# A change to a kernel

A Trainium2 kernel in raw Bass. Each change is traced through the code before it is run; then its result is given, and at the end why.

## The inputs

From the reference program:

~~~python
kernel_name = 'mk_decoder_preln_d2_seqx_r4_7b8302'
~~~

The reference program's inputs, by name, type and shape:

~~~text
x: float32 [4, 1024, 256]
ctx_1024: float32 [4, 77, 256]
L0_attn_rms_weight: float32 [256]
L0_attn_W_in: float32 [256, 832]
L0_attn_gate_bias: float32 [256]
L0_attn_W_out: float32 [256, 256]
L0_xattn_Wq: float32 [256, 8, 128]
L0_xattn_Wkv: float32 [256, 8, 256]
L0_xattn_Wproj: float32 [8, 128, 256]
L0_xattn_b_proj: float32 [256]
L0_ffn_gate_w: float32 [16, 256]
L0_ffn_expert_bias: float32 [16]
L0_ffn_w_gate: float32 [16, 256, 256]
L0_ffn_w_up: float32 [16, 256, 256]
L0_ffn_w_down: float32 [16, 256, 256]
L0_ffn_shared_gate_w: float32 [256, 256]
L0_ffn_shared_up_w: float32 [256, 256]
L0_ffn_shared_down_w: float32 [256, 256]
L1_attn_Wqk: float32 [256, 512]
L1_attn_bqk: float32 [512]
L1_attn_Wv: float32 [256, 256]
L1_attn_bv: float32 [256]
L1_attn_Wn: float32 [256, 16]
L1_attn_bn: float32 [16]
L1_attn_Wo: float32 [256, 256]
L1_attn_bo: float32 [256]
L1_xattn_Wq: float32 [256, 256]
L1_xattn_bq: float32 [256]
L1_xattn_Aq: float32 [16, 256]
L1_xattn_Bq: float32 [256, 16]
L1_xattn_Wf: float32 [512, 256]
L1_xattn_bf: float32 [512]
L1_xattn_Af: float32 [16, 256]
L1_xattn_Bf: float32 [512, 16]
L1_xattn_Wp: float32 [256, 256]
L1_xattn_bp: float32 [256]
L1_xattn_Ap: float32 [16, 256]
L1_xattn_Bp: float32 [256, 16]
L1_ffn_W_base: float32 [256, 256]
L1_ffn_b_base: float32 [256]
L1_ffn_Wd1: float32 [8, 256, 64]
L1_ffn_bd1: float32 [8, 64]
L1_ffn_Wd2: float32 [8, 64, 256]
L1_ffn_bd2: float32 [8, 256]
L1_ffn_Wa_down: float32 [8, 256, 64]
L1_ffn_ba_down: float32 [8, 64]
L1_ffn_Wa_up: float32 [8, 64, 256]
L1_ffn_ba_up: float32 [8, 256]
~~~

## The kernel

This version passes the check below. Parts that the changes do not touch are left out, as marked.

~~~python
from contextlib import ExitStack
import concourse.bass as bass
from concourse import mybir
ALU = mybir.AluOpType
ACT = mybir.ActivationFunctionType
F32 = mybir.dt.float32
F32R = mybir.dt.float32r
AX_X = mybir.AxisListType.X
P = 128
B, S, D = 4, 1024, 256
TOK = B * S
NT = TOK // P
KD = D // P
CH = 512
NC = TOK // CH
TPC = CH // P
EPS = 1e-5
def after(eng, sem, t, depth, per=1):
    if isinstance(t, int) and t < depth:
        return
    eng.wait_ge(sem, (t - depth + 1) * per)
def pipeline(eng, n, unroll, lags, step, per=None, ahead=False):
    most = max(lag[0] if isinstance(lag, tuple) else lag for lag in lags)
    head = -(-(most + 2) // unroll) * unroll
    tail = (n - head) % unroll + (unroll if ahead else 0)
    def at(i, off, whole):
        for lag in lags:
            item = off - (lag[0] if isinstance(lag, tuple) else lag)
            if whole or 0 <= item < n:
                more = () if per is None else (i * (unroll // per) + item // per,)
                step(i * unroll + item, item % unroll, lag, *more)
    for t in range(min(head, n + most)):
        at(0, t, False)
    if n - tail > head:
        with eng.Fori(0, (n - tail - head) // unroll) as i:
            for u in range(unroll):
                at(i, head + u, True)
    for t in range(max(head, n - tail), n + most):
        at(0, t, False)
class Core:
    def __init__(self, nc, ctx):
        self.nc, self.ctx = nc, ctx
# ... lines 43 to 51 left out
    def sb(self, name, shape, dt=F32, ctx=None):
        return (ctx or self.ctx).enter_context(self.nc.sbuf_tensor(name, shape, dt))
    def ps(self, name, shape, ctx):
        return ctx.enter_context(self.nc.psum_tensor(name, shape, F32))
    def sem(self, name):
        self.branch_sems.append(self.nc.alloc_semaphore(name=name))
        return self.branch_sems[-1]
# ... lines 59 to 67 left out
def load_and_constants(core, x_in):
    nc = core.nc
    loaded, made, done = core.sem("x_loaded"), core.sem("zeroed"), core.sem("ident_made")
# ... lines 71 to 89 left out
def row_stats(core, tag, rms=False, weights=(), loads=(), zeros=(), ones=(), scaled=None):
    nc, x, st, mean, rstd = core.nc, core.x, core.stats, core.mean, core.rstd
    with ExitStack() as ctx:
        tmp = core.sb(f"{tag}_tmp", [P, 6, NT], ctx=ctx)
        stats_in, dve, rooted = core.sem(f"{tag}_stats"), core.sem(f"{tag}_dve"), core.sem(f"{tag}_sqrt")
        var_ready = core.sem(f"{tag}_var")
        gap, var, std, r1, r2 = (tmp[:, j, :] for j in range(5))
        w_in = [core.sem(f"{tag}_stage_w{n}_in") for n in range(len(weights))]
        w_high, w_low, in_, filled, w_scaled = (
            core.sem(f"{tag}_stage_{q}") for q in ("whigh", "wlow", "in", "filled", "wscaled"))
        with nc.Block() as block:
# ... lines 101 to 109 left out
            def _(pool):
# ... lines 111 to 114 left out
                for n, (raw, _, high, low) in enumerate(weights):
                    pool.wait_ge(w_high, n + 1)
                    nc.gpsimd.tensor_tensor(low, raw, high.bitcast(F32), ALU.subtract).then_inc(w_low, 1)
# ... lines 118 to 122 left out
            def _(v):
                links = [0]
                def link(ins):
                    links[0] += 1
                    ins.then_inc(dve, 1)
                    v.wait_ge(dve, links[0])
# ... lines 129 to 140 left out
                nc.vector.tensor_scalar(r2, var, EPS, None, ALU.add).then_inc(var_ready, 1)
# ... lines 142 to 145 left out
                if rms:
# ... lines 147 to 150 left out
                    nc.vector.tensor_scalar(r2, var, 1e-6, None, ALU.add).then_inc(var_ready, 1)
# ... lines 152 to 155 left out
            def _(a):
                for arrived, (raw, _, high, _) in zip(w_in, weights):
                    a.wait_ge(arrived, 16)
                    if scaled is not None and arrived is w_in[0]:
                        a.wait_ge(in_, 16 * len(loads))
                        for k in range(KD):
                            nc.scalar.activation(raw[:, k], raw[:, k], ACT.Copy, scale=scaled[:, k:k + 1]).then_inc(w_scaled, 1)
                        a.wait_ge(w_scaled, KD)
                    nc.scalar.activation(high, raw, ACT.Copy).then_inc(w_high, 1)
# ... lines 165 to 167 left out
class Norm:
    def __init__(self, core, tag, ctx, turned_banks, whole=False, resident=None):
        self.core = core
# ... lines 171 to 177 left out
        self.s_whole = core.sem(f"{tag}_xwhole") if whole else None
        self.normed, self.turn, self.high, self.low = (
            core.sem(f"{tag}_{n}") for n in ("normed", "turned", "xhigh", "xlow"))
# ... lines 181 to 184 left out
    def normalise(self, v, c, s):
        core, nc = self.core, self.core.nc
# ... lines 187 to 200 left out
    def take(self, a, c, s):
# ... lines 202 to 204 left out
        if self.whole is not None:
            nc.scalar.activation(self.whole[:, s], source, ACT.Copy).then_inc(self.s_whole, 1)
            a.wait_ge(self.s_whole, c + 1)
            source = self.whole[:, s]
        nc.scalar.activation(self.hi(c, s), source, ACT.Copy).then_inc(self.high, 1)
    def take_low(self, v, c, s):
        v.wait_ge(self.high, c + 1)
        source = self.turned[:, 0:KD, :] if self.whole is None else self.whole[:, s]
        self.core.nc.vector.tensor_tensor(self.lo(c, s), source, self.hi(c, s).bitcast(F32),
                                          ALU.subtract).then_inc(self.low, 1)
def experts(core, moe_w, gate_w, expert_bias):
# ... lines 216 to 218 left out
    with ExitStack() as ctx:
# ... lines 220 to 228 left out
        hh = core.sb("moe_hh", [P, 2, 2, CH], F32R, ctx)
        hl = core.sb("moe_hl", [P, 2, 2, CH], F32R, ctx)
        gu = core.ps("moe_gu", [P, 2, 2, CH], ctx)
        y = core.ps("moe_y", [P, 2, TPC, D], ctx)
        s_raw, s_wh, s_wl = core.sem("moe_raw_in"), core.sem("moe_whigh"), core.sem("moe_wlow")
        s_gu, s_silu, s_h, s_hh, s_hl, s_y, s_acc = (
            core.sem(f"moe_{n}") for n in ("gu", "silu", "h", "hhigh", "hlow", "y", "acc"))
        n = NE * NC
        with nc.Block() as block:
# ... lines 238 to 245 left out
            def _(pool):
                def low(t, u, lag):
                    pool.wait_ge(s_wh, t + 1)
                    nc.gpsimd.tensor_tensor(wl[:, 1 - u], raw[:], wh[:, 1 - u].bitcast(F32), ALU.subtract).then_inc(s_wl, 1)
                pipeline(pool, NE - 1, 2, [0], low)
            @block.scalar
            def _(a):
                def weights_high(e, u):
                    a.wait_ge(s_raw, e * 16)
                    after(a, s_y, e, 2, NC)
                    nc.scalar.activation(wh[:, u], raw[:], ACT.Copy).then_inc(s_wh, 1)
                def step(t, u, e, more=True):
# ... lines 258 to 261 left out
                    for ib in range(2):
                        a.wait_ge(s_h, 2 * t + ib + 1)
                        after(a, s_y, t, 2)
                        nc.scalar.activation(hh[:, u % 2, ib], h[:, ib], ACT.Copy).then_inc(s_hh, 1)
# ... lines 266 to 275 left out
            def _(v):
                def step(t, u, lag, e):
                    if lag == 0:
                        for ib in range(2):
# ... lines 280 to 282 left out
                            nc.vector.tensor_tensor(h[:, ib], act_g[:, ib], gu[:, ib, 1, :], ALU.mult).then_inc(s_h, 1)
                        for ib in range(2):
                            v.wait_ge(s_hh, 2 * t + ib + 1)
                            nc.vector.tensor_tensor(hl[:, u % 2, ib], h[:, ib], hh[:, u % 2, ib].bitcast(F32),
                                                    ALU.subtract).then_inc(s_hl, 1)
                    else:
# ... lines 289 to 291 left out
                        for j in range(TPC):
                            tile = c * TPC + j
                            w = comb[:].rearrange("p e t -> p (e t)")[:, bass.ds(e * NT + tile, 1)]
                            ins = nc.vector.scalar_tensor_tensor(out=x[:, tile, :], in0=y[:, u % 2, j, :], scalar=w,
                                                                 in1=x[:, tile, :], op0=ALU.mult, op1=ALU.add)
# ... lines 297 to 299 left out
            def _(pe):
                def step(t, u, lag, e):
# ... lines 302 to 316 left out
                    else:
                        pe.wait_ge(s_hl, 2 * t + 2)
                        after(pe, s_acc, t, 2)
                        for j in range(TPC):
                            for ib in range(2):
                                ins = mm3(nc, y[:, u % 2, j, :],
                                          [r[:, u % 2, ib, j * P:(j + 1) * P] for r in (hh, hl)],
# ... lines 324 to 337 left out
def route(core, gate_w, expert_bias, XH, XL, comb, first_expert):
    nc, x = core.nc, core.x
    E, K_TOP, ROUTE_SCALE = 16, 8, 2.826
    with ExitStack() as ctx:
        gw = core.sb("moe_gw", [P, KD, E], ctx=ctx)
        gwh, gwl = (core.sb(f"moe_gw{n}", [P, KD, E], F32R, ctx) for n in "hl")
# ... lines 344 to 354 left out
        s_gates, s_gcopy, s_rows, s_score, dve, s_top = (
            core.sem(f"moe_{q}") for q in ("gates", "gcopy", "grows", "score", "rdve", "top"))
        with nc.Block() as block:
            @block.tensor
            def _(pe):
                def step(c, u, lag):
                    if lag == 0:
                        after(pe, norm.low, c, 2)
                        norm.turned = turned[:, u]
                        norm.transpose(pe, c, u)
                    else:
                        pe.wait_ge(norm.low, c + 1)
# ... lines 367 to 371 left out
                pipeline(pe, NC, 2, [0, 1], step)
# ... lines 373 to 375 left out
                ins.then_inc(s_rows, 1)
            @block.scalar
            def _(a):
                def step(c, u, lag):
                    if lag == 0:
                        norm.turned = turned[:, u]
                        norm.take(a, c, u)
                    else:
                        a.wait_ge(s_gates, c + 1)
                        nc.scalar.activation(gT[:, bass.ds(c * CH, CH)], gates[0:E, u, :], ACT.Copy).then_inc(s_gcopy, 1)
                pipeline(a, NC, 2, [0, 1], step)
                a.wait_ge(s_rows, 1)
                nc.scalar.activation(score[:], rows[:], ACT.Sigmoid).then_inc(s_score, 1)
            @block.vector
            def _(v):
                def step(c, u, lag):
                    if lag == 0:
                        norm.normalise(v, c, u)
# ... lines 394 to 396 left out
                pipeline(v, NC, 2, [0, 1], step)
                v.wait_ge(s_score, 1)
                nc.vector.tensor_tensor(sel[:], score[:], bias[:].unsqueeze(1).to_broadcast([P, NT, E]),
                                        ALU.add).then_inc(dve, 1)
# ... lines 401 to 409 left out
                nc.vector.tensor_tensor(score[:], left[:], score[:], ALU.mult).then_inc(dve, 1)
                v.wait_ge(dve, 3)
                nc.vector.tensor_reduce(total[:], score[:], AX_X, ALU.add).then_inc(dve, 1)
# ... lines 413 to 415 left out
                nc.vector.tensor_scalar(total[:], total[:], ROUTE_SCALE, None, ALU.mult).then_inc(dve, 1)
                v.wait_ge(dve, 6)
                nc.vector.tensor_tensor(comb[:, 0:E, :], score[:].rearrange("p t e -> p e t"),
                                        total[:].unsqueeze(1).to_broadcast([P, E, NT]), ALU.mult).then_inc(dve, 1)
                nc.vector.memset(comb[:, E:E + 1, :], 1.0).then_inc(dve, 1)
                v.wait_ge(dve, 8)
def picked_adapter(core, w, out):
    nc, x = core.nc, core.x
    E, H = 8, 64
    EB = E // 2
    SEQ_CH = S // CH
    with ExitStack() as ctx:
        XH = core.sb("ffn_xh", [P, KD, TOK], F32R, ctx)
        XL = core.sb("ffn_xl", [P, KD, TOK], F32R, ctx)
        bd1 = core.sb("ffn_bd1", [P, EB], ctx=ctx)
# ... lines 431 to 434 left out
        wau = core.sb("ffn_wau", [H + 1, E, D], ctx=ctx)
        bad = core.sb("ffn_bad", [H, E], ctx=ctx)
        first = core.sb("ffn_first", [P, E], ctx=ctx)
        base_row = core.sb("ffn_base_row", [H + 1, D], ctx=ctx)
        ones = core.sb("ffn_ones", [P, P], ctx=ctx)
        with ExitStack() as inner:
            w1 = [core.sb(f"ffn_w1{q}", [P, KD, E * H], F32R, inner) for q in "hl"]
            w2 = [core.sb(f"ffn_w2{q}", [P, E, D], F32R, inner) for q in "hl"]
            with ExitStack() as staging:
                raw1 = core.sb("ffn_raw1", [P, KD, E * H], ctx=staging)
                raw2 = core.sb("ffn_raw2", [P, E, D], ctx=staging)
                row_stats(core, "ffn", weights=[(raw1[:], w["Wd1"], w1[0][:], w1[1][:]), (raw2[:], w["Wd2"], w2[0][:], w2[1][:])],
                          loads=[(bd1[:], w["bd1"]), (bd2[:], w["bd2"]), (w_base[:], w["W_base"]), (wad[:], w["Wa_down"]),
                                 (wau[0:H], w["Wa_up"]), (wau[H:H + 1], w["ba_up"]), (bad[:], w["ba_down"]),
                                 (first[:], w["first"].partition_broadcast(P))],
                          zeros=[base_row[0:H]], ones=[ones[:]])
            h = core.sb("ffn_h", [P, 2, CH], ctx=inner)
            hh = core.sb("ffn_hh", [P, 2, EB, CH], F32R, inner)
            hl = core.sb("ffn_hl", [P, 2, EB, CH], F32R, inner)
# ... lines 454 to 460 left out
            s_hp, s_relu, s_hh, s_hl, s_rp, s_gap, s_sq, s_bp, s_bx, s_row = (
                core.sem(f"ffn_{q}") for q in ("hp", "relu", "hhigh", "hlow", "rp", "gap", "sq", "bp", "bx", "row"))
            NR = E * KD
            banks = [rp[:, 0, :], rp[:, 1, :], hp[:, 0, :], hp[:, 1, :]]
            with nc.Block() as block:
                @block.sync
                def _(sp):
                    sp.dma_start(base_row[H:H + 1], w["b_base"].rearrange("(o n) -> o n", o=1)).then_inc(s_row, 16)
                    sp.wait_ge(s_row, 16)
                @block.tensor
                def _(pe):
# ... lines 472 to 474 left out
                    def rebuild(c, u):
                        pe.wait_ge(norm.low, c + 1)
                        for q in range(EB):
                            m = c * EB + q
# ... lines 479 to 490 left out
                                                       w_base[:, k, :], start=(k == 0), stop=(k == KD - 1))
                        ins.then_inc(s_bp, 1)
                        for e in range(E):
                            pe.wait_ge(s_hl, c * EB + e // 2 + 1)
                            for k in range(KD):
                                n = e * KD + k
                                m = c * NR + n
                                if n in (2, 3):
                                    pe.wait_ge(s_relu, c * EB + n + 1)
                                elif not (isinstance(c, int) and m < 2):
                                    pe.wait_ge(s_gap, m - 3)
                                mm3(nc, banks[n % 4], [v[:, e, k * P:(k + 1) * P] for v in w2],
                                    (hh[:, u, e // 2, :], hl[:, u, e // 2, :]), start=True, stop=True).then_inc(s_rp, 1)
                    turn(0, 0)
                    def turn_then(c, u):
                        turn(c + 1, 1 - u)
                        rebuild(c, u)
                    turn_then(0, 0)
                    turn_then(1, 1)
                    with pe.Fori(1, NC // 2 - 1) as i:
                        turn_then(i * 2, 0)
                        turn_then(i * 2 + 1, 1)
                    turn_then(NC - 2, 0)
                    rebuild(NC - 1, 1)
# ... lines 515 to 527 stand in the diff
                            nc.scalar.activation(h[:, q % 2], hp[:, q % 2, :], ACT.Relu, bias=bd1[:, q:q + 1]).then_inc(s_relu, 1)
# ... lines 529 to 555 stand in the diff
                            ins = nc.vector.tensor_tensor(x[:, t, :], x[:, t, :], bp[:, j, :], ALU.add)
                        ins.then_inc(s_bx, 1)
                        for e in range(E):
                            for k in range(KD):
                                m = c * NR + e * KD + k
                                v.wait_ge(s_rp, m + 1)
                                if not (isinstance(c, int) and m < 2):
                                    v.wait_ge(s_sq, m - 1)
# ... lines 564 to 570 stand in the diff
        usel = core.sb("ffn_usel", [H + 1, B, D], ctx=ctx)
        dbias = core.sb("ffn_dbias", [H, B], ctx=ctx)
        bprod = core.sb("ffn_bprod", [H, B, E], ctx=ctx)
        dh, dl = (core.sb(f"ffn_d{q}", [P, B, KD, H], F32R, ctx) for q in "hl")
        uh, ul = (core.sb(f"ffn_u{q}", [H + 1, B, D], F32R, ctx) for q in "hl")
        a_ = core.sb("ffn_a", [H, 2, CH], ctx=ctx)
        ah = core.sb("ffn_ah", [H + 1, 2, CH], F32R, ctx)
        al = core.sb("ffn_al", [H + 1, 2, CH], F32R, ctx)
# ... lines 579 to 586 stand in the diff
        with nc.Block() as block:
            @block.tensor
            def _(pe):
                pe.wait_ge(s_sum, 2)
                nc.tensor.matmul(tp[:], ones[:], pick[:, 3].rearrange("p b e -> p (b e)"), start=True, stop=True).then_inc(s_tot, 1)
                pe.wait_ge(s_low, 1)
                for c in range(NC + 1):
                    if c < NC:
                        after(pe, s_a, c, 2)
                        for k in range(KD):
                            ins = mm3(nc, ap[:, c % 2, :], (dh[:, c // SEQ_CH, k, :], dl[:, c // SEQ_CH, k, :]),
                                      (XH[:, k, c * CH:(c + 1) * CH], XL[:, k, c * CH:(c + 1) * CH]),
                                      start=(k == 0), stop=(k == KD - 1))
                        ins.then_inc(s_ap, 1)
                    if c:
# ... lines 602 to 609 stand in the diff
                                      (uh[:, d // SEQ_CH, :], ul[:, d // SEQ_CH, :]), start=True, stop=True)
                        ins.then_inc(s_op, 1)
            @block.gpsimd
# ... lines 613 to 624 stand in the diff
                    nc.scalar.activation(a_[:, c % 2], ap[:, c % 2, :], ACT.Relu, bias=dbias[:, c // SEQ_CH:c // SEQ_CH + 1]).then_inc(s_a, 1)
# ... lines 626 to 631 stand in the diff
                def link(ins):
                    links[0] += 1
                    ins.then_inc(dve, 1)
                    v.wait_ge(dve, links[0])
                lv = loss[:].rearrange("p (b c) e k -> p b c e k", c=SEQ_CH)
                link(nc.vector.tensor_tensor(pick[:, 0], lv[:, :, 0, :, 0], lv[:, :, 0, :, 1], ALU.add))
                nc.vector.tensor_tensor(pick[:, 1], lv[:, :, 1, :, 0], lv[:, :, 1, :, 1], ALU.add).then_inc(s_sum, 1)
                v.wait_ge(s_sum, 1)
                nc.vector.tensor_tensor(pick[:, 3], pick[:, 0], pick[:, 1], ALU.add).then_inc(s_sum, 1)
                v.wait_ge(s_tot, 1)
                link(nc.vector.tensor_scalar(total, tp[:].rearrange("p (b e) -> p b e", e=E), -1.0, None, ALU.mult))
                link(nc.vector.tensor_reduce(best[:, 0], total, AX_X, ALU.max))
                link(nc.vector.tensor_tensor(cand, total, best[:, 0].unsqueeze(2).to_broadcast([P, B, E]), ALU.is_equal))
                link(nc.vector.tensor_tensor(cand, cand, first[:].unsqueeze(1).to_broadcast([P, B, E]), ALU.mult))
                link(nc.vector.tensor_reduce(best[:, 1], cand, AX_X, ALU.max))
                link(nc.vector.tensor_tensor(hot, cand, best[:, 1].unsqueeze(2).to_broadcast([P, B, E]), ALU.is_equal))
                link(nc.vector.tensor_tensor(bprod[:], hot[0:H], bad[:].unsqueeze(1).to_broadcast([H, B, E]), ALU.mult))
                nc.vector.tensor_reduce(dbias[:], bprod[:], AX_X, ALU.add).then_inc(dve, 1)
                links[0] += 1
                for e in range(E):
                    for b in range(B):
                        if e == 0:
                            ins = nc.vector.tensor_scalar(dsel[:, b], wad[:, :, e, :], hot[:, b, e:e + 1], None, ALU.mult)
                        else:
# ... lines 656 to 683 stand in the diff
                        xv = x[:, d * TPC:(d + 1) * TPC, :]
                        nc.vector.tensor_tensor(xv, xv, op[:, d % 2], ALU.add).then_inc(s_x, 1)
            @block.sync
            def _(sp):
                for c in range(NC):
                    sp.wait_ge(s_x, c + 1)
                    sp.dma_start(out_v[:, c * TPC:(c + 1) * TPC, :], x[:, c * TPC:(c + 1) * TPC, :]).then_inc(s_out, 16)
                sp.wait_ge(s_out, 16 * NC)
def soft_attention(core, w):
    nc, x = core.nc, core.x
    H, E, L = 8, 128, w["ctxT"].shape[-1] // B
    HL = H * L
    HB = 4
    J = -(-(HL + 1) // P)
    SCALE = E ** -0.5
    with ExitStack() as ctx:
        ah, al = (core.sb(f"xa_a{q}", [P, KD, B, HL], F32R, ctx) for q in "hl")
        vw = core.sb("xa_vw", [P, B, J, D], ctx=ctx)
        with ExitStack() as inner:
            ctxT = core.sb("xa_ctxT", [P, KD, B * L], ctx=inner)
            wk, wv = (core.sb(f"xa_{q}", [P, KD, H, E], ctx=inner) for q in ("wk", "wv"))
            wqT, wproj = (core.sb(f"xa_{q}", [P, H, D], ctx=inner) for q in ("wqT", "wproj"))
            kvT = core.sb("xa_kvT", [P, 2, H, B * L], ctx=inner)
            row_stats(core, "xa", loads=[(ctxT[:], w["ctxT"]), (wk[:], w["Wk"]), (wqT[:], w["WqT"]), (wv[:], w["Wv"]),
# ... lines 708 to 712 left out
            s_kv, s_kvc, s_ap, s_ah, s_al, s_vp, s_vs, s_pack, s_row = (
                core.sem(f"xa_{q}") for q in ("kv", "kvcopy", "ap", "ahigh", "alow", "vp", "vs", "pack", "biasrow"))
# ... lines 715 to 722 left out
            s_packs = (s_pack, core.sem("xa_pack_odd"))
            sent = [sum(1 for q in parts if q[0] <= hd and q[0] % 2 == hd % 2) for hd in range(H)]
            with nc.Block() as block:
# ... lines 726 to 747 left out
                def _(a):
                    for m in range(2 * H):
                        a.wait_ge(s_kv, m + 1)
                        nc.scalar.activation(kvT[:, m // H, m % H, :], kv[:, m % 2, 0:B * L], ACT.Copy).then_inc(s_kvc, 1)
                    for m in range(2 * H):
                        a.wait_ge(s_ap, m + 1)
                        nc.scalar.activation(ah[:, m % 2, :, (m // 2) * L:(m // 2 + 1) * L],
                                             ap[:, m % 2, 0:B * L].rearrange("p (b l) -> p b l", b=B), ACT.Copy).then_inc(s_ah, 1)
                @block.vector
                def _(v):
                    for m in range(2 * H):
                        v.wait_ge(s_ah, m + 1)
                        part = (slice(None), m % 2, slice(None), slice((m // 2) * L, (m // 2 + 1) * L))
                        nc.vector.tensor_tensor(al[part], ap[:, m % 2, 0:B * L].rearrange("p (b l) -> p b l", b=B),
                                                ah[part].bitcast(F32), ALU.subtract).then_inc(s_al, 1)
# ... lines 763 to 786 left out
        s_counted = core.sem("xa_counted")
        s_s, s_top, s_sub, s_exp, s_sum, s_inv, s_pn, s_pt, s_ptc, s_o, s_x, s_pad = (
            core.sem(f"xa_{q}") for q in ("scores", "top", "sub", "exp", "sum", "inv", "pn", "pt", "ptcopy", "o", "x", "pad"))
# ... lines 790 to 794 left out
        with nc.Block() as block:
            @block.tensor
            def _(pe):
                norm.turned = sp_[:, 1]
                norm.transpose(pe, 0, 0)
                def step(t, u, lag, c):
                    if lag == 0:
                        j, cs = u % TPC, u // TPC
                        if j == 0:
                            pe.wait_ge(norm.low, c + 1)
                        if j == 3:
                            if isinstance(c, int) and c == NC - 1:
                                pe.wait_ge(s_sub, 4 * c + 1)
                            else:
                                pe.wait_ge(norm.low, c + 2)
# ... lines 810 to 842 left out
                pipeline(pe, NT, 2 * TPC, [0, 2, 3], step, per=TPC, ahead=True)
            @block.scalar
            def _(a):
                norm.turned = sp_[:, 1]
                norm.take(a, 0, 0)
                def step(t, u, lag, c):
                    if lag == 0:
# ... lines 850 to 852 left out
                        if j == 1 and not (isinstance(c, int) and c == NC - 1):
# ... lines 854 to 856 left out
                            norm.take(a, c + 1, 1 - cs)
                    else:
                        a.wait_ge(s_pt, t + 1)
                        after(a, s_o, t, 2)
                        nc.scalar.activation(pt[:, u % 2], pp[:].rearrange("p g n -> p (g n)")[:, 0:J * P], ACT.Copy).then_inc(s_ptc, 1)
                pipeline(a, NT, 2 * TPC, [2, 0], step, per=TPC, ahead=True)
            @block.gpsimd
            def _(pool):
                nc.gpsimd.memset(pn[:, :, HL:HL + 1], 1.0).then_inc(s_pad, 1)
                nc.gpsimd.memset(pn[:, :, HL + 1:], 0.0).then_inc(s_pad, 1)
                def step(t, u, lag):
                    pool.wait_ge(s_inv, t + 1)
                    after(pool, s_pt, t, NS)
                    nc.gpsimd.tensor_tensor(pn[:, u % NS, 0:HL].rearrange("p (h l) -> p h l", l=L),
                                            e[:, u % NS].rearrange("p (h l) -> p h l", l=L),
                                            inv[:, u % NS].unsqueeze(2).to_broadcast([P, H, L]), ALU.mult).then_inc(s_pn, 1)
                pipeline(pool, NT, NS, [0], step)
            @block.vector
            def _(v):
                norm.normalise(v, 0, 0)
                norm.turned = sp_[:, 1]
                norm.take_low(v, 0, 0)
                def step(t, u, lag, c):
                    j, cs = u % TPC, u // TPC
                    if lag == 0:
                        last = isinstance(c, int) and c == NC - 1
                        if j == 0 and not last:
                            norm.normalise(v, c + 1, 1 - cs)
                        v.wait_ge(s_s, t + 1)
                        after(v, s_sum, t, NS)
# ... lines 887 to 890 left out
                        nc.vector.tensor_tensor(e[:, u % NS].rearrange("p (g h l) -> p g h l", h=HB, l=L), s_view(tiles[u]),
                                                top[:, u % NS].rearrange("p (g h) -> p g h", h=HB).unsqueeze(3).to_broadcast([P, 2, HB, L]),
                                                ALU.subtract).then_inc(s_sub, 1)
# ... lines 894 to 896 left out
                    elif lag == 1:
                        v.wait_ge(s_exp, t + 1)
                        nc.vector.tensor_reduce(total[:, u % NS], e[:, u % NS].rearrange("p (h l) -> p h l", l=L),
                                                AX_X, ALU.add).then_inc(s_sum, 1)
                        v.wait_ge(s_sum, t + 1)
                        nc.vector.reciprocal(inv[:, u % NS], total[:, u % NS]).then_inc(s_inv, 1)
                    else:
                        v.wait_ge(s_o, t + 1)
                        nc.vector.tensor_tensor(x[:, t, :], op[:, u % 2, 0:D], x[:, t, :], ALU.add).then_inc(s_x, 1)
# ... lines 906 to 909 left out
def gated_chunks(core, w):
# ... lines 911 to 917 left out
    with ExitStack() as ctx:
# ... lines 919 to 923 left out
        woh, wol = (core.sb(f"gc_wo{n}", [P, KD, D], F32R, ctx) for n in "hl")
        head_row = core.sb("gc_head_row", [NH, KD, P], ctx=ctx)
        with ExitStack() as inner:
            wih, wil = (core.sb(f"gc_wi{n}", [P, KD, PROJ * P], F32R, inner) for n in "hl")
# ... lines 928 to 944 left out
            s_rows, s_xup, s_gp, s_kp, s_xp, s_qp, s_zp, s_g, s_z, s_q, s_vx, s_vk, s_cut, s_rx, s_rk, s_ck, s_prod, s_lse, s_lcopy = (
                core.sem(f"gc_{n}") for n in ("rows", "xup", "gp", "kp", "xp", "qp", "zp", "g", "z", "q", "vx", "vk", "cut",
# ... lines 947 to 949 left out
            with nc.Block() as block:
                @block.tensor
                def _(pe):
# ... lines 953 to 957 left out
                    def step(c, u, lag):
# ... lines 959 to 962 left out
                        elif lag == 1:
                            pe.wait_ge(norm.low, c + 1)
# ... lines 965 to 977 left out
                        else:
                            pe.wait_ge(s_prod, c + 1)
                            after(pe, s_lcopy, c, 1)
                            if isinstance(c, int):
                                pe.wait_ge(norm.low, min(c + 3, NC))
                            else:
                                pe.wait_ge(norm.low, c + 3)
# ... lines 985 to 991 left out
                def _(a):
                    def step(c, u, lag):
# ... lines 994 to 996 left out
                        else:
# ... lines 998 to 1004 left out
                            nc.scalar.activation(q[:, cols(c)], kq[:, 1, :], ACT.Copy).then_inc(s_q, 1)
# ... lines 1006 to 1009 left out
                def _(pool):
                    def step(c, u, lag):
# ... lines 1012 to 1014 left out
                        nc.gpsimd.tensor_tensor(prod[:, u], rk[:], q[:, cols(c)].unsqueeze(1).to_broadcast([P, KD, CH]),
                                                ALU.mult).then_inc(s_prod, 1)
                    pipeline(pool, NC, 2, [0], step)
                @block.vector
                def _(v):
                    nc.vector.tensor_scalar(onep[:], core.rstd_ln[:], 1.0, None, ALU.add).then_inc(s_rows, 1)
                    nc.vector.scalar_tensor_tensor(out=mr[:], in0=core.mean[:], scalar=-1.0, in1=core.rstd_ln[:],
                                                   op0=ALU.mult, op1=ALU.mult).then_inc(s_rows, 1)
                    v.wait_ge(s_rows, 2)
                    def step(c, u, lag):
                        if lag == 0:
                            norm.normalise(v, c, u)
                            v.wait_ge(norm.normed, c + 1)
                            for j in range(TPC):
                                t = c * TPC + j
                                nc.vector.tensor_scalar(x[:, t, :], x[:, t, :], onep[:, bass.ds(t, 1)], mr[:, bass.ds(t, 1)],
                                                        ALU.mult, ALU.add).then_inc(s_xup, 1)
                            norm.take_low(v, c, u)
                        elif lag == 1:
# ... lines 1034 to 1037 left out
                            nc.vector.scalar_tensor_tensor(out=vk[:], in0=g[:], scalar=1.0,
                                                           in1=kq[:, 0, :].unsqueeze(1).to_broadcast([P, KD, CH]),
                                                           op0=ALU.subtract, op1=ALU.mult).then_inc(s_vk, 1)
                            v.wait_ge(s_xp, c + 1)
                            nc.vector.scalar_tensor_tensor(out=vx[:], in0=g[:], scalar=1.0, in1=xp[:],
                                                           op0=ALU.subtract, op1=ALU.mult).then_inc(s_vx, 1)
# ... lines 1044 to 1049 left out
                            nc.vector.tensor_tensor_scan(rk[:].rearrange("p k n -> p (k n)"), g[:].rearrange("p k n -> p (k n)"),
                                                         vk[:].rearrange("p k n -> p (k n)"), 0.0, ALU.mult, ALU.subtract).then_inc(s_rk, 1)
# ... lines 1052 to 1065 left out
        with ExitStack() as inner:
            xpre = core.sb("gc_xpre", [P, B, KD, P], ctx=inner)
            bp = core.ps("gc_bp", [P, B * KD, P], inner)
            s_kb, s_xpre, s_bp, s_xb, s_mask = (core.sem(f"gc_{n}") for n in ("kb", "xpre", "bp", "xb", "mask"))
            with nc.Block() as block:
                @block.vector
                def _(v):
                    heads = core.head_of[:].unsqueeze(2).to_broadcast([P, HB, NCK])
                    for b in range(B):
                        for k in range(KD):
                            first_rows = run_x[:, k, b * S:(b + 1) * S].rearrange("p (n s) -> p n s", s=SCAN)[:, :, 0]
                            nc.vector.tensor_tensor(xpre[:, b, k].rearrange("p (h n) -> p h n", h=HB),
                                                    first_rows.unsqueeze(1).to_broadcast([P, HB, NCK]), heads, ALU.mult).then_inc(s_xpre, 1)
                    for b in range(B):
                        for k in range(KD):
                            nc.vector.tensor_tensor(kb[:, b, k].rearrange("p (h n) -> p h n", h=HB),
                                                    ck[:, k, b * NCK:(b + 1) * NCK].unsqueeze(1).to_broadcast([P, HB, NCK]),
                                                    heads, ALU.mult).then_inc(s_kb, 1)
# ... lines 1084 to 1091 left out
                def _(a):
                    a.wait_ge(s_bp, 1)
                    nc.scalar.activation(xb[:].rearrange("p b k n -> p (b k) n"), bp[:], ACT.Copy).then_inc(s_xb, 1)
# ... lines 1095 to 1113 left out
        s_counted = core.sem("gb_counted")
# ... lines 1115 to 1118 left out
        (s_qs, s_s, s_mk, s_m1, s_top, s_sub, s_exp, s_t1, s_sum, s_inv, s_wn, s_wnl, s_wt, s_wtc, s_xc, s_r, s_o, s_y1, s_y2,
         s_y, s_yh, s_yl, s_out, s_x) = (core.sem(f"gb_{n}") for n in (
# ... lines 1121 to 1124 left out
        with nc.Block() as block:
            @block.gpsimd
            def _(pool):
                def step(c, u, lag):
# ... lines 1129 to 1131 left out
                    else:
                        pool.wait_ge(s_inv, c + 1)
                        after(pool, s_wt, c, 2)
                        nc.gpsimd.tensor_tensor(heads(wn[:, u, :, 0:NW]), heads(wt[:, u, :, 0:NW]),
                                                inv[:, u].unsqueeze(3).to_broadcast([P, TPC, NH, NCK]), ALU.mult).then_inc(s_wn, 1)
# ... lines 1137 to 1178 left out
            def _(a):
                def step(c, u, lag, b):
# ... lines 1181 to 1183 left out
                    elif lag[1] == "weights":
                        if u == 0:
                            after(a, s_o, c, 1)
                            nc.scalar.activation(xcur[:].rearrange("p k n -> p (k n)"),
                                                 xb[:].rearrange("p b k n -> p (b k n)")[:, bass.ds(b * (KD * P), KD * P)],
                                                 ACT.Copy).then_inc(s_xc, 1)
# ... lines 1190 to 1192 left out
                        nc.scalar.activation(wts[:], wo_[:], ACT.Copy).then_inc(s_wtc, 1)
                    else:
                        a.wait_ge(s_y, c + 1)
                        after(a, s_out, c, 2)
                        nc.scalar.activation(yh[:, u], y2[:], ACT.Copy).then_inc(s_yh, 1)
                pipeline(a, NC, 2, [(1, "weights"), (0, "exp"), (1, "high")], step, per=2)
            @block.vector
            def _(v):
                def step(c, u, lag):
                    cols = bass.ds(c * CH, CH)
                    if lag[1] == "scores":
# ... lines 1204 to 1218 left out
                        nc.vector.tensor_tensor(heads(wt[:, u, :, 0:NW]), heads(wt[:, u, :, 0:NW]),
                                                top[:, u].unsqueeze(3).to_broadcast([P, TPC, NH, NCK]), ALU.subtract).then_inc(s_sub, 1)
# ... lines 1221 to 1259 left out
        wqk = [core.sb(f"la_wqk{n}", [P, KD, 2 * D], F32R, ctx) for n in "hl"]
        wkv = [core.sb(f"la_wkv{n}", [P, KD, 2 * D], F32R, ctx) for n in "hl"]
        wn = [core.sb(f"la_wn{n}", [P, KD, NH], F32R, ctx) for n in "hl"]
# ... lines 1263 to 1540 left out
        wq = [core.sb(f"lo_wq{n}", [P, KD, D], F32R, ctx) for n in "hl"]
        wp = core.sb("lo_wp", [P, KD, D], ctx=ctx)
        kb = [core.sb(f"lo_kb{n}", [P, B, 2, HL], F32R, ctx) for n in "hl"]
# ... lines 1544 to 1650 left out
        q = [core.sb(f"lo_q{n}", [P, 2, KD, CH], F32R, ctx) for n in "hl"]
# ... lines 1652 to 1863 left out
        core = Core(nc, ctx)
# ... lines 1865 to 1867 left out
        core.counted = True
        soft_attention(core, w["soft"])
        core.end_branch()
        core.counted = True
        experts(core, w["moe"]["weights"], w["moe"]["gate_w"], w["moe"]["expert_bias"])
        core.end_branch()
        core.counted = False
        linear_attention(core, w["linear"])
        core.end_branch()
        core.counted = True
        lora_attention(core, w["lora"])
        core.end_branch()
        core.counted = True
        picked_adapter(core, w["adapter"], out)
def kernel(**inputs):
# ... lines 1883 to 1906 left out
    operands = {
# ... lines 1908 to 1924 left out
        "lora": dict(
            W=feature_rows(np.concatenate([a["L1_xattn_Wq"], a["L1_xattn_Wf"], a["L1_xattn_Wp"]]).T),
            A=np.stack([a["L1_xattn_Aq"], a["L1_xattn_Af"], a["L1_xattn_Ap"]], axis=1),
            B=np.concatenate([a["L1_xattn_Bq"], a["L1_xattn_Bf"], a["L1_xattn_Bp"]]).T,
# ... lines 1929 to 1951 left out
~~~

## The check

Each version is built for the chip and then run in the instruction-level simulator with its race detector on. The run must end, and the outputs must be finite and agree with the reference within bounds. A version can fail by a data race, a semaphore race, a deadlock, NaN or inf, wrong values, a read of memory that it has not written, or a refusal by the build. The simulator fills memory that was never written with NaN and refuses most reads of bytes that still belong to an earlier tile.

## Change 1, to the kernel above

~~~diff
--- before.py
+++ after.py
@@ -515,13 +515,13 @@
                 @block.scalar
                 def _(a):
                     def step(c, u, lag):
-                        if lag == 0:
+                        if lag[1] == "take":
                             after(a, s_bp, c, 2)
                             after(a, s_gap, c, 2, NR)
                             after(a, norm.low, c, 2)
                             norm.take(a, c, u)
                             return
-                        for q in range(EB):
+                        for q in range(EB) if lag[1] == "hidden" else ():
                             m = c * EB + q
                             a.wait_ge(s_hp, m + 1)
                             after(a, s_hl, m, 2)
@@ -529,27 +529,29 @@
                             after(a, s_rp, c, 2, NR)
                             a.wait_ge(s_relu, m + 1)
                             nc.scalar.activation(hh[:, u, q], h[:, q % 2], ACT.Copy).then_inc(s_hh, 1)
-                        for e in range(E):
+                        for e in range(E) if lag[1] == "square" else ():
                             for k in range(KD):
                                 m = c * NR + e * KD + k
                                 a.wait_ge(s_gap, m + 1)
                                 after(a, s_sq, m, 2)
                                 nc.scalar.activation(junk[:, k], gap[:, (e * KD + k) % 2], ACT.Square,
                                                      accum_out=loss[:].rearrange("p c e k -> p (c e k)")[:, bass.ds(m, 1)]).then_inc(s_sq, 1)
-                    pipeline(a, NC, 2, [0, 1], step)
+                    pipeline(a, NC, 2, [(1, "hidden"), (0, "take"), (1, "square")], step)
                 @block.vector
                 def _(v):
                     def step(c, u, lag):
-                        if lag == 0:
+                        if lag[1] == "normalise":
                             norm.normalise(v, c, u)
                             return
-                        if lag == 1:
+                        if lag[1] == "low":
                             norm.take_low(v, c, u)
                             return
-                        for q in range(EB):
-                            v.wait_ge(s_hh, c * EB + q + 1)
-                            nc.vector.tensor_tensor(hl[:, u, q], h[:, q % 2], hh[:, u, q].bitcast(F32),
-                                                    ALU.subtract).then_inc(s_hl, 1)
+                        if lag[1] == "hidden":
+                            for q in range(EB):
+                                v.wait_ge(s_hh, c * EB + q + 1)
+                                nc.vector.tensor_tensor(hl[:, u, q], h[:, q % 2], hh[:, u, q].bitcast(F32),
+                                                        ALU.subtract).then_inc(s_hl, 1)
+                            return
                         v.wait_ge(s_bp, c + 1)
                         for j in range(TPC):
                             t = c * TPC + j
@@ -564,7 +566,7 @@
                                 nc.vector.scalar_tensor_tensor(out=gap[:, (e * KD + k) % 2], in0=banks[(e * KD + k) % 4], scalar=bd2[:, k, e:e + 1],
                                                                in1=norm.whole[:, u, k], op0=ALU.add,
                                                                op1=ALU.subtract).then_inc(s_gap, 1)
-                    pipeline(v, NC, 2, [0, 1, 2], step)
+                    pipeline(v, NC, 2, [(0, "normalise"), (2, "hidden"), (1, "low"), (2, "gaps")], step)
         pick = core.sb("ffn_pick", [P, 4, B, E], ctx=ctx)
         best = core.sb("ffn_best", [P, 2, B], ctx=ctx)
         dsel = core.sb("ffn_dsel", [P, B, KD, H], ctx=ctx)
@@ -579,8 +581,8 @@
         tp = core.ps("ffn_total", [P, B * E], ctx)
         ap = core.ps("ffn_ap", [H, 2, CH], ctx)
         op = core.ps("ffn_op", [P, 2, TPC, D], ctx)
-        s_sum, s_tot, dve, s_sel, s_high, s_low, s_rows = (
-            core.sem(f"ffn_{q}") for q in ("sum", "tot", "pdve", "selected", "shigh", "slow", "arows"))
+        s_sum, s_tot, dve, s_down, s_up, s_high, s_low, s_rows = (
+            core.sem(f"ffn_{q}") for q in ("sum", "tot", "pdve", "down_picked", "up_picked", "shigh", "slow", "arows"))
         s_ap, s_a, s_ah, s_al, s_op, s_x, s_out = (core.sem(f"ffn_{q}") for q in ("ap", "a", "ah", "al", "op", "x", "out"))
         total, cand, hot = pick[:, 0], pick[:, 1], pick[:, 2]
         out_v = out.rearrange("b (t p) d -> p (b t) d", p=P)
@@ -602,8 +604,9 @@
                         d = c - 1
                         pe.wait_ge(s_al, d + 1)
                         if d == 0:
-                            pe.wait_ge(s_low, 2)
                             pe.wait_ge(s_rows, 2)
+                        if d % SEQ_CH == 0:
+                            pe.wait_ge(s_low, d // SEQ_CH + 2)
                         after(pe, s_x, d, 2)
                         for j in range(TPC):
                             ins = mm3(nc, op[:, d % 2, j, :], [q[:, d % 2, j * P:(j + 1) * P] for q in (ah, al)],
@@ -613,12 +616,22 @@
             def _(pool):
                 nc.gpsimd.memset(ah[H:H + 1].bitcast(F32), 1.0).then_inc(s_rows, 1)
                 nc.gpsimd.memset(al[H:H + 1].bitcast(F32), 0.0).then_inc(s_rows, 1)
+                pool.wait_ge(dve, 7)
+                for b in range(B):
+                    for e in range(E):
+                        if e:
+                            pool.wait_ge(s_up, b * E + e)
+                        nc.gpsimd.scalar_tensor_tensor(out=usel[:, b, :], in0=wau[:, e, :], scalar=hot[0:H + 1, b, e:e + 1],
+                                                       in1=base_row[:] if e == 0 else usel[:, b, :],
+                                                       op0=ALU.mult, op1=ALU.add).then_inc(s_up, 1)
             @block.scalar
             def _(a):
-                a.wait_ge(s_sel, 1)
+                def up_high(b):
+                    a.wait_ge(s_up, (b + 1) * E)
+                    nc.scalar.activation(uh[:, b], usel[:, b], ACT.Copy).then_inc(s_high, 1)
+                a.wait_ge(s_down, 1)
                 nc.scalar.activation(dh[:], dsel[:], ACT.Copy).then_inc(s_high, 1)
-                a.wait_ge(s_sel, 2)
-                nc.scalar.activation(uh[:], usel[:], ACT.Copy).then_inc(s_high, 1)
+                up_high(0)
                 for c in range(NC):
                     a.wait_ge(s_ap, c + 1)
                     after(a, s_al, c, 2)
@@ -626,6 +639,8 @@
                     after(a, s_op, c, 2)
                     a.wait_ge(s_a, c + 1)
                     nc.scalar.activation(ah[0:H, c % 2], a_[:, c % 2], ACT.Copy).then_inc(s_ah, 1)
+                    if c % SEQ_CH == SEQ_CH - 1 and c < NC - 1:
+                        up_high(c // SEQ_CH + 1)
             @block.vector
             def _(v):
                 links = [0]
@@ -656,28 +671,23 @@
                             ins = nc.vector.scalar_tensor_tensor(out=dsel[:, b], in0=wad[:, :, e, :], scalar=hot[:, b, e:e + 1],
                                                                  in1=dsel[:, b], op0=ALU.mult, op1=ALU.add)
                     if e == E - 1:
-                        ins.then_inc(s_sel, 1)
+                        ins.then_inc(s_down, 1)
                     else:
                         link(ins)
                 v.wait_ge(s_high, 1)
                 nc.vector.tensor_tensor(dl[:], dsel[:], dh[:].bitcast(F32), ALU.subtract).then_inc(s_low, 1)
-                for e in range(E):
-                    for b in range(B):
-                        ins = nc.vector.scalar_tensor_tensor(out=usel[:, b, :], in0=wau[:, e, :], scalar=hot[0:H + 1, b, e:e + 1],
-                                                             in1=base_row[:] if e == 0 else usel[:, b, :],
-                                                             op0=ALU.mult, op1=ALU.add)
-                    if e == E - 1:
-                        ins.then_inc(s_sel, 1)
-                    else:
-                        link(ins)
-                v.wait_ge(s_high, 2)
-                nc.vector.tensor_tensor(ul[:], usel[:], uh[:].bitcast(F32), ALU.subtract).then_inc(s_low, 1)
+                def up_low(b):
+                    v.wait_ge(s_high, b + 2)
+                    nc.vector.tensor_tensor(ul[:, b], usel[:, b], uh[:, b].bitcast(F32), ALU.subtract).then_inc(s_low, 1)
+                up_low(0)
                 for c in range(NC + 1):
                     if c < NC:
                         v.wait_ge(s_ah, c + 1)
                         after(v, s_op, c, 2)
                         nc.vector.tensor_tensor(al[0:H, c % 2], a_[:, c % 2], ah[0:H, c % 2].bitcast(F32),
                                                 ALU.subtract).then_inc(s_al, 1)
+                        if c % SEQ_CH == SEQ_CH - 1 and c < NC - 1:
+                            up_low(c // SEQ_CH + 1)
                     if c:
                         d = c - 1
                         v.wait_ge(s_op, d + 1)
~~~

### Trace

1. The hunks in order.
   - Scalar `step`, first Block: tags `take`, `hidden` and `square` replace lags 0 and 1; the order becomes hidden(c-1), take(c), square(c-1). It touches `h`, `hh`, `hp`, `norm.whole`, `gap`, `junk`, `loss`.
   - Vector `step`: the order becomes normalise(t), hidden(t-2), low(t-1), gaps(t-2). It touches `hl`, `x`, `bp`, `gap`, `banks`.
   - Semaphores: `s_sel` is replaced by `s_down` and `s_up`.
   - PE, second Block: `s_low` is waited per sequence.
   - Pool: 32 `scalar_tensor_tensor` into `usel`, after `dve` 7.
   - Scalar: `up_high(b)`. Vector: the `usel` loop is removed and `up_low(b)` added.

2. Does `pipeline` accept the tagged lags? It uses `lag[0] if isinstance(lag, tuple) else lag` for both `most` and `item`. For vector, most=2 and head=4; for scalar, most=1, so ceil(3/2)*2=4. NC=8 gives tail 0 and `Fori(0, 2)`. The items cover 0..7 for every tag, because the last loop runs t=8 up to 8+most-1. `for q in range(EB) if lag[1] == "hidden" else ()` is a conditional iterable, and each tag runs one body. Closed.

3. Can the new orders deadlock? Scalar pass c+1 does hidden(c), take(c+1), square(c). Vector pass c+2 does normalise(c+2), hidden(c), low(c+1), gaps(c). PE does turn(c+1), then rebuild(c).
   - hidden(c) on scalar needs `s_hp`, from rebuild(c) behind `pe.wait_ge(norm.low, c + 1)`, which is low(c) in vector pass c+1. At q=2 `after(a, s_hl, m, 2)` needs hl of q=0, vector pass c+2, which precedes low(c+1). So vector reaches it without take(c+1).
   - take(c+1) needs `s_bp` >= c (rebuild(c-1)), `s_gap` >= c*NR (gaps through c-1, vector pass c+1), `norm.low` >= c, and the turn of c+1, which PE issues before rebuild(c).
   - low(c+1) needs take(c+1), which now follows hidden(c) on scalar. hidden(c) needs vector hidden(c), already ahead of low(c+1). No cycle.
   - gaps(c) waits `s_sq` at m-1; square(c) stands after take(c+1) on scalar, which needs no gaps of chunk c. PE's `s_gap` and `s_hl` waits are met in the same vector pass or an earlier one.

4. The first trip by number: vector t=0 normalises 0; scalar t=0 takes 0; vector t=1 normalises 1 and does low(0). PE rebuild(0) opens at `norm.low` 1. Scalar t=1 does relu and high for q=0,1, then stops at q=2 for `s_hl` 1. Vector t=2 normalises 2, then hidden(0) supplies it. Scalar continues with take(1), so vector low(1) is met, then gaps(0). A middle trip, c=4, has the same shape with the slot waits active: hidden(4) needs `s_rp` >= 3*16=48, made by rebuild(2), earlier on PE. The last: vector t=9 does hidden(7) and gaps(7), while scalar t=8 does hidden(7) and square(7). The waits inside `normalise` and `turn` are left out. Any wait there on completed earlier chunks is met by the order above, but those lines cannot be checked directly.

5. Is any buffer overwritten early by the new order?
   - `h[:, q % 2]`: relu m waits for hl m-2.
   - `hh[:, u, q]`: guarded by `after(a, s_rp, c, 2, NR)`.
   - `hl[:, u, q]`: no visible wait on `s_rp`, but `v.wait_ge(s_hh, ...)` follows the scalar write that did wait for it, and gaps(c-2) earlier on vector waited for every `s_rp` of chunk c-2. Ordered.
   - `norm.whole` slot u: gaps(c) reads it at vector pass c+2; take(c+2) waits `s_gap` >= (c+1)*16, exactly the end of chunk c. Closed.

6. Could ACT and Vector meet in one `hp` bank? gaps read `banks[2]` and `banks[3]`, which are `hp`; relu reads `hp[:, q % 2]`. The Trainium skill's PSUM page calls two engines in one bank and quadrant a collision, reads included. Scalar reaches hidden(c) only after square(c-1), whose last pass waits for the last gap of chunk c-1. Conversely the PE writes of chunk c into banks 2 and 3 for n=2,3 wait `s_relu` at c*EB+3 and c*EB+4, so the last relus are complete before a gap reads those banks. Closed.

7. Pool's start: is `hot` complete at `dve` 7? The links count pick0=1, total=2, best0=3, is_equal=4, mult=5, best1=6, hot=7. The two `pick` operations in between use `s_sum`. So `pool.wait_ge(dve, 7)` is exactly `hot`, and each link is waited on before the next, so 7 cannot be met by another increment. `bprod` and `dbias` come as 8 and 9 and write other buffers.

8. Operands: `usel`, `wau`, `hot`, `base_row` all come from `core.sb`, so the rule that GpSimd cannot touch PSUM is kept. Shapes are 65 partitions by 256, with a [65,1] fp32 scalar. `wau` rows 0..63 and 64 are loaded in `row_stats`. `base_row` is zeroed there, and row 64 comes by DMA with `sp.wait_ge(s_row, 16)` in the earlier Block. At e=0 `in1` is `base_row`, so `usel` is not read before written. Whether Pool implements `scalar_tensor_tensor` the Trainium skill does not say; the kernel already uses Pool for `tensor_tensor`, and this remains the residual legality risk.

9. The `s_up` arithmetic: (b,e) makes the value b*8+e+1. For e>=1 `pool.wait_ge(s_up, b * E + e)` is the completion of (b,e-1), satisfying the skill's GPSIMD warning that consecutive Pool instructions are no barrier between cores. e=0 reads nothing from the preceding instruction and writes another row. `up_high(b)` waits (b+1)*8: 8, 16, 24, 32. All increments come from one engine, and no count is skipped.

10. `s_high`: dh=1, uh0=2, uh1=3, uh2=4, uh3=5; `up_low(b)` waits b+2. `s_low`: dl=1, ul_b=b+2; PE waits `d // SEQ_CH + 2` at d=0,2,4,6, that is 2,3,4,5. With SEQ_CH=2 the updates fall after c=1,3,5, giving b=1,2,3. PE reads `uh[:, d // SEQ_CH]`, finished before `ul` of the same b. `usel[:, b]` is final by then, ordered Pool to scalar to vector.

11. Deadlock in that Block: at c=1 scalar waits only Pool in `up_high(1)`; vector does al(1), then `up_low(1)`, waiting for scalar after ah(1). ah(1) needs ap(1), which PE issues before op(0). op(0) needs al(0) and `s_low` 2, already given. At c=3, ah(3) needs `s_op` >= 2, so op(1), which PE issues in pass 2 after al(1) and without `s_low` 3. op(2) comes in pass 3 and needs `s_low` 3, given at vector pass 1. The last, c=7, adds nothing. No cycle.

12. Waits lost with `s_sel`: `a.wait_ge(s_down, 1)` still covers `dbias`, because the first `dsel` link waits for `dve` 10, beyond 9. `s_rows` 2 is still waited at d=0, so row 64 of `ah` and `al` is set. Each `usel` row keeps its e order, so the values do not change.

13. Weighing: the riskiest new access is Pool's read of `hot` with its chained `usel`, closed by `pool.wait_ge(dve, 7)` and the `s_up` waits. The reordered pipeline closes on `after(a, s_hl, m, 2)` being served before low(c+1). What remains open is whether the build takes the Pool instruction, and the left-out waits. The forecast is a pass.

Verdict before the run: it passes the check (chance of passing: 83 in 100).

### Result

The version was refused by the build.

~~~text
ValueError: I-17236: Engine Pool is invalid for TensorScalarPtr instruction. Must be DVE. A scalar_tensor_tensor runs only on the Vector engine (DVE), and the compiler refuses the program. Use nc.vector.scalar_tensor_tensor
  line 1959, in kernel: decoder(nc, out, aps)
  line 1891, in decoder: picked_adapter(core, w["adapter"], out)
  line 615, in picked_adapter: @block.gpsimd
  line 624, in _: nc.gpsimd.scalar_tensor_tensor(out=usel[:, b, :], in0=wau[:, e, :], scalar=hot[0:H + 1, b, e:e + 1],
~~~

## Trying a fix

The message says that Pool is invalid for TensorScalarPtr and that `scalar_tensor_tensor` runs only on the Vector engine. Lines 615 and 624 are the Pool function of `picked_adapter` and the call into `usel[:, b, :]`. The change set this off by moving that call from `nc.vector` to `nc.gpsimd`; step 8 left its legality open. No other printed Pool line issues it. A repair has to form `wau * hot` and add it to `base_row` or `usel` with instructions that Pool takes. Returning the loop to Vector would give up the move. Pool already runs `tensor_tensor` with an operand broadcast along its last dimension, so one product per sequence and eight chained additions suffice. The product needs its own buffer, a completion wait, and a wait before the next sequence overwrites it.

~~~diff
--- before.py
+++ after.py
@@ -572,4 +572,5 @@
         dsel = core.sb("ffn_dsel", [P, B, KD, H], ctx=ctx)
         usel = core.sb("ffn_usel", [H + 1, B, D], ctx=ctx)
+        uprod = core.sb("ffn_uprod", [H + 1, E, D], ctx=ctx)
         dbias = core.sb("ffn_dbias", [H, B], ctx=ctx)
         bprod = core.sb("ffn_bprod", [H, B, E], ctx=ctx)
@@ -582,6 +583,6 @@
         ap = core.ps("ffn_ap", [H, 2, CH], ctx)
         op = core.ps("ffn_op", [P, 2, TPC, D], ctx)
-        s_sum, s_tot, dve, s_down, s_up, s_high, s_low, s_rows = (
-            core.sem(f"ffn_{q}") for q in ("sum", "tot", "pdve", "down_picked", "up_picked", "shigh", "slow", "arows"))
+        s_sum, s_tot, dve, s_down, s_uprod, s_up, s_high, s_low, s_rows = (
+            core.sem(f"ffn_{q}") for q in ("sum", "tot", "pdve", "down_picked", "up_product", "up_picked", "shigh", "slow", "arows"))
         s_ap, s_a, s_ah, s_al, s_op, s_x, s_out = (core.sem(f"ffn_{q}") for q in ("ap", "a", "ah", "al", "op", "x", "out"))
         total, cand, hot = pick[:, 0], pick[:, 1], pick[:, 2]
@@ -619,10 +620,14 @@
                 pool.wait_ge(dve, 7)
                 for b in range(B):
+                    if b:
+                        pool.wait_ge(s_up, b * E)
+                    nc.gpsimd.tensor_tensor(uprod[:], wau[:], hot[0:H + 1, b].unsqueeze(2).to_broadcast([H + 1, E, D]),
+                                            ALU.mult).then_inc(s_uprod, 1)
+                    pool.wait_ge(s_uprod, b + 1)
                     for e in range(E):
                         if e:
                             pool.wait_ge(s_up, b * E + e)
-                        nc.gpsimd.scalar_tensor_tensor(out=usel[:, b, :], in0=wau[:, e, :], scalar=hot[0:H + 1, b, e:e + 1],
-                                                       in1=base_row[:] if e == 0 else usel[:, b, :],
-                                                       op0=ALU.mult, op1=ALU.add).then_inc(s_up, 1)
+                        nc.gpsimd.tensor_tensor(usel[:, b, :], uprod[:, e, :], base_row[:] if e == 0 else usel[:, b, :],
+                                                ALU.add).then_inc(s_up, 1)
             @block.scalar
             def _(a):
~~~

In this Block Pool now issues only `tensor_tensor` and `memset`, both used on Pool in this kernel already. `s_up` still reaches 8, 16, 24 and 32, and its wait at `b * E` protects `uprod` before reuse. `uprod` adds 8 KiB per partition after the larger inner buffers are released, and one semaphore is added. The products and order of additions stay the same. The remaining risk is a fault in the reordered first Block that the build refusal hid, so a pass is likely. Chance of passing: 84 in 100.

The patched version failed with a data race.

~~~text
RaceCondition: Serialization hazard (Pool instruction with Q7 core 0 writing SBUF partitions 64-79 then Pool instruction with Q7 core 4 writing SBUF partitions 64-79): the earlier instruction is Pool instruction #206 and engine Pool is only synchronized with Pool instructions through #204 when the current instruction issues; two Q7 cores both reading, or both writing, the same 16 SBUF partitions at the same time can corrupt data and hang the Pool engine (seen on trn2 hardware). Make the Pool engine wait for the earlier instruction's completion before it issues the current one.
Earlier instruction:
I-17234 :  PL Memset out=[dt.float32@ffn_al_set+65536:[[1024, 1], [1, 1024]]] mode=Const constant=0  update:S[ffn_arows]++1
Current instruction:
[cut]
~~~

### A second try, on top of the first

The run shows that the first cause was right: the build takes the new Pool instructions, and a fault that the refusal hid now shows. The current instruction's text is cut. Pool #206 is the memset of `al[H:H + 1]`, at partition 64; likely #205 is that of `ah`. Q7 cores are counted from the operand's start partition, so core 0 writes partitions 64-79 there. Next comes the product into `uprod`, which starts at partition 0 and reaches row 64 through core 4. Between them stands only `pool.wait_ge(dve, 7)`, which says nothing of Pool's own memsets. Moving the selection to Pool brought this pair about. Pool must wait for both memsets; every later Pool instruction there starts at partition 0, so one `s_rows` wait suffices.

~~~diff
--- before.py
+++ after.py
@@ -618,4 +618,5 @@
                 nc.gpsimd.memset(ah[H:H + 1].bitcast(F32), 1.0).then_inc(s_rows, 1)
                 nc.gpsimd.memset(al[H:H + 1].bitcast(F32), 0.0).then_inc(s_rows, 1)
+                pool.wait_ge(s_rows, 2)
                 pool.wait_ge(dve, 7)
                 for b in range(B):
~~~

Both memsets increment `s_rows` before this wait and depend on nothing, so the count of 2 is always reached and PE's wait on the same count is unchanged. After it, core 0 has finished partitions 64-79 before core 4 writes there. All following operands start at partition 0, which keeps each core on its own partitions, and the product and sums already wait on each other. No space or semaphore is added; a further hidden race in this Block is the remaining risk. Chance of passing: 88 in 100.

The patched version passed the check.

The pass confirms that Pool takes the products and sums, and that `pool.wait_ge(s_rows, 2)` ends the hazard; the patched version was not run on a chip. The patch cures both faults and keeps the selection on Pool. It gives up the fused instruction, and its single `uprod` makes each later product wait for the previous sequence's last sum. The first try's forecast placed the remaining risk in the "reordered first Block"; the race lay in the second.

## Why change 1 failed

The choice of engine decides the refusal: the build's message gives that rule, and `nc.vector` in the removed loop kept it.

The second fault has its own rule, given by the race message: two Q7 cores must not both read, or both write, the same 16 partitions at once. Cores are numbered from an operand's start partition, so a change of start that gives the same partitions to another core in this way needs a wait for Pool's own earlier instruction. Before the change, these memsets were the last work in this Pool function, so nothing after them there could use another core on those partitions.

On a chip. The build refuses this version, so no program exists and nothing reaches a chip.

The trace in hindsight. Step 8 went wrong where it left the new call's legality as a residual risk supported by Pool's use of `tensor_tensor`, and step 13 still forecast a pass. Legality was inferred from a different instruction. The printed code gave a warning, not a proof: its Pool compute calls before the change are `tensor_tensor` and `memset`, while every other printed `scalar_tensor_tensor` is `nc.vector`.

Step 9 applied the warning about Q7 cores only within the `usel` chain. It did not compare the two memsets, which start at row `H`, with the work on rows from 0 that follows them. Step 12 looked at `s_rows` only as PE's wait.

Steps 7, 9, 10 and 12 count correctly. The patched version keeps `dve` 7, `s_up` 8 to 32, `s_high` and `s_low`, and it passed with them.

To carry over. When a change moves an instruction to another engine, check that this very instruction is allowed there; that Pool accepts `tensor_tensor` does not show that it accepts `scalar_tensor_tensor`, which the build takes only on the Vector engine. On Pool, also compare the start partitions of instructions with no completion wait between them, and wait where a new start makes two cores both read, or both write, the same 16 partitions, or makes one read what the other wrote.
